# Gate-table fallback row loaded once and broadcast to all partitions through TensorE and three PSUM banks, with the PSUM banks and gate prefills rearranged

A Trainium2 kernel in raw Bass, reviewed for correctness before it was run.

## The reference

~~~python
import numpy as np
import jax
import jax.numpy as jnp
def _softmax(x, axis=-1):
    return jax.nn.softmax(x, axis=axis)
def _gelu(x):
    return jax.nn.gelu(x, approximate=True)
def _silu(x):
    return jax.nn.silu(x)
def _sigmoid(x):
    return jax.nn.sigmoid(x)
def _layernorm(x, axis=-1, eps=1e-05):
    m = jnp.mean(x, axis=axis, keepdims=True)
    v = jnp.var(x, axis=axis, keepdims=True)
    return (x - m) / jnp.sqrt(v + eps)
def _scatter_add(tgt, idx, src, axis=0):
    return tgt.at[idx].add(src)
def _segment_sum(src, seg, n):
    return jax.ops.segment_sum(src, seg, n)
kernel_name = 'mk_rec_standalone_d1_rec_r8_596371'
def setup_inputs(seed: int=0):
    np.random.seed(seed)
    _w = jnp.asarray
    def _rec_inputs():
        import jax
        import jax.numpy as jnp
        _rk = jax.random.key(seed)
        r_state = -0.000928989 + 1.00043 * jax.random.normal(jax.random.fold_in(_rk, 1), (2048, 256), jnp.float32)
        r_token = jax.random.randint(jax.random.fold_in(_rk, 2), (2048,), 49, 31986, jnp.int32)
        return (r_state, r_token)
    r_state, r_token = _rec_inputs()
    def _L0_rec_setup():
        import jax, jax.numpy as jnp
        import numpy as np
        VOCAB = 4000
        HIDDEN = 256
        NLAYERS = 6
        BATCH = 512
        key = jax.random.key(seed)
        k1, k2, k3, k4 = jax.random.split(key, 4)
        state = jax.random.normal(k1, (BATCH, HIDDEN), dtype=jnp.float32)
        token = jax.random.randint(k2, (BATCH,), 0, VOCAB, dtype=jnp.int32)
        ih = jax.random.normal(k3, (NLAYERS, VOCAB, HIDDEN), dtype=jnp.float32) * 0.02
        hh = jax.random.normal(k4, (NLAYERS, HIDDEN, HIDDEN), dtype=jnp.float32) * 0.02
        return {'state': state, 'token': token, 'ih': ih, 'hh': hh}
    _L0_rec_all = _L0_rec_setup()
    _L0_rec_in = {k: v for k, v in _L0_rec_all.items() if k in ('ih', 'hh')}
    del _L0_rec_all
    return {'r_state': r_state, 'r_token': r_token, 'L0_rec_ih': _L0_rec_in['ih'], 'L0_rec_hh': _L0_rec_in['hh']}
def reference(r_state, r_token, L0_rec_ih, L0_rec_hh):
    import jax
    import jax.numpy as jnp
    def _L0_rec_ref(state, token, ih, hh):
        import jax, jax.numpy as jnp
        import numpy as np
        VOCAB = 4000
        HIDDEN = 256
        NLAYERS = 6
        BATCH = 512
        n_layers = ih.shape[0]
        for i in range(n_layers):
            gate = ih[i][token]
            state = jnp.tanh(state + jnp.matmul(state, hh[i]) * gate)
        return state
    y = _L0_rec_ref(r_state, r_token, L0_rec_ih, L0_rec_hh)
    return y
_drawn_inputs = setup_inputs
def setup_inputs(seed=0):
    import zlib
    import numpy as np
    out = dict(_drawn_inputs(seed))
    spreads = {}
    factors = {'L0_rec_ih': 3.854, 'L0_rec_hh': 3.835}
    for name, (base, spread) in spreads.items():
        noise = np.random.default_rng([zlib.crc32(name.encode()), seed]).standard_normal(out[name].shape)
        drawn = base * np.exp(spread * noise) if base else spread * noise
        out[name] = jnp.asarray(drawn.astype(out[name].dtype))
    for name, factor in factors.items():
        out[name] = (out[name] * factor).astype(out[name].dtype)
    return out
~~~

## The kernel before

This version passed the check below.

~~~python
import concourse.bass as bass
from concourse import mybir
from contextlib import ExitStack
def gated_recurrence(nc, token, state_cols, state_rows, weights, gate_rows, out):
    fp32, fp16 = mybir.dt.float32, mybir.dt.float16
    i32, u32 = mybir.dt.int32, mybir.dt.uint32
    ALU = mybir.AluOpType
    ACT = mybir.ActivationFunctionType
    P = 128
    ROWS = token.shape[0]
    LAYERS, _, KC, HID = weights.shape
    VOCAB = gate_rows.shape[0] - (P - 1)
    TILES = ROWS // P
    PAIR = 2
    PAIRS = TILES // PAIR
    LAST = LAYERS - 1
    SPLIT = LAYERS - 1
    order = [(l, q) for l in range(LAYERS) for q in range(PAIRS)]
    at = {lq: i for i, lq in enumerate(order)}
    STEPS = len(order)
    END = STEPS - 1
    DMA_PAIRS = (1, 3, 5, 7)
    LAST_TURN = (LAST - 1, PAIRS - 1)
    TURN_LAG = 3
    HEAD_LAG, HEAD_ROWS_LAG = 3, 1
    REST_LAG, REST_ROWS_LAG = 4, 2
    LAST_ON_DVE = (3, 5, 6, 7)
    WHOLE = 3
    ACT_FILLS = {-1: (4, 6, 9, 11), 0: (13,), 1: (15,)}
    DVE_FILLS = {-1: (3, 5, 7, 8, 10, 12), 0: (14,)}
    GROUPS = ((0, 1), (1, SPLIT))
    SUMS_AT = {0: 0, 2: 1, 3: 2, 4: 3, 5: 4}
    TOTALS_AT = {3: 0, 8: 1}
    HEADS_AT = {3: 0, 9: 1, 17: 2, 25: 3, 33: 4}
    RESTS_AT = {4: 0, 10: 1, 18: 2, 26: 3, 34: 4}
    WARM = 9
    TOP = 14
    STATE_SCALE = float(2 ** 15)
    MANTISSA, BIAS = 23, 127
    INDEX_STEPS, SCALE_STEPS = 3, 4
    LOAD_LAG = 3
    PRODUCTS, TURNED, COPIES = 3, 2, 2
    def by_dma(i):
        return order[i][0] < LAST and order[i][1] in DMA_PAIRS and order[i] != LAST_TURN
    def by_pe(i):
        return order[i][0] < LAST and not by_dma(i)
    def on_pool(i):
        layer, q = order[i]
        return layer > 0 and not (layer == LAST and q in LAST_ON_DVE)
    def pe_turns(i):
        return sum(by_pe(n) for n in range(i + 1))
    def dma_turns(i):
        return sum(by_dma(n) for n in range(i + 1))
    def pool_adds(i):
        return sum(on_pool(n) for n in range(i + 1))
    def vector_adds(i):
        return i + 1 - pool_adds(i)
    def landed(l, q):
        return 16 * (l + 1)
    def cuts(i):
        return [slice(j, j + 1) for j in range(PAIR)] if i == END else [slice(0, PAIR)]
    with ExitStack() as ctx:
        def sb(name, shape, dt):
            return ctx.enter_context(nc.sbuf_tensor(name, shape, dt))
        def ps(name, shape, dt):
            return ctx.enter_context(nc.psum_tensor(name, shape, dt))
        def sem(name):
            return ctx.enter_context(nc.semaphore(name))
        state = sb("state", [P, TILES, HID], fp32)
        first_cols = sb("first_cols", [P, PAIRS, KC, PAIR * P], fp32)
        split_cols = sb("split_cols", [P, PAIRS, 2, PAIR, KC, P], fp16)
        split_rows = sb("split_rows", [P, PAIRS, 2, PAIR, HID], fp16)
        gates = sb("gates", [P, TILES, LAYERS, HID], fp32)
        last_row = sb("last_row", [P, LAYERS * HID], fp32)
        sums = sb("sums", [P, PAIRS, PAIR, HID], fp32)
        w_full = sb("w_full", [P, LAYERS, KC * HID], fp32)
        w_head = sb("w_head", [P, SPLIT, KC * HID], fp16)
        w_rest = sb("w_rest", [P, SPLIT, KC * HID], fp16)
        w_abs = sb("w_abs", [P, KC * HID], fp32)
        w_sum = sb("w_sum", [P, SPLIT], fp32)
        w_total = sb("w_total", [P, SPLIT], fp32)
        w_expo = sb("w_expo", [P, SPLIT], i32)
        w_up = sb("w_up", [P, SPLIT], i32)
        w_down = sb("w_down", [P, SPLIT], i32)
        ones = sb("ones", [P, P], fp32)
        ident = sb("ident", [P, P], fp32)
        tok = sb("tok", [P, TILES], i32)
        wrap = sb("wrap", [P, TILES], fp32)
        tok_wrapped = sb("tok_wrapped", [P, TILES], fp32)
        index = sb("index", [P, TILES], u32)
        limit = sb("limit", [P, 1], i32)
        limit_f = sb("limit_f", [P, 1], fp32)
        products = [ps(f"products{n}", [P, PAIR, HID], fp32) for n in range(PRODUCTS)]
        turned = [ps(f"turned{n}", [P, PAIR, KC, P], fp32) for n in range(TURNED)]
        copies = [ps(f"copies{n}", [P, PAIR, HID], fp32) for n in range(COPIES)]
        spare = ps("spare", [P, PAIR, HID], fp32)
        tok_in = sem("tok_in")
        last_in = sem("last_in")
        w_in = [sem(f"w_in{l}") for l in range(LAYERS)]
        cols_in = [sem(f"cols_in{q}") for q in range(PAIRS)]
        rows_in = [sem(f"rows_in{q}") for q in range(PAIRS)]
        gates_in = [sem(f"gates_in{q}") for q in range(PAIRS)]
        act_filled = sem("act_filled")
        vector_filled = sem("vector_filled")
        ident_zero = sem("ident_zero")
        ident_ready = sem("ident_ready")
        limit_ready = sem("limit_ready")
        ones_ready = sem("ones_ready")
        index_steps = sem("index_steps")
        scale_steps = sem("scale_steps")
        w_sum_ready = sem("w_sum_ready")
        total_ready = sem("total_ready")
        w_head_ready = sem("w_head_ready")
        w_rest_ready = sem("w_rest_ready")
        product_ready = sem("product_ready")
        gated_ready = sem("gated_ready")
        vector_added = sem("vector_added")
        pool_added = sem("pool_added")
        state_ready = sem("state_ready")
        turned_ready = sem("turned_ready")
        turned_in = [sem(f"turned_in{q}") for q in range(PAIRS)]
        copy_ready = sem("copy_ready")
        head_ready = sem("head_ready")
        rest_ready = sem("rest_ready")
        head_rows_ready = sem("head_rows_ready")
        rest_rows_ready = sem("rest_rows_ready")
        stored = sem("stored")
        def pair_rows(t, q):
            return t[:, PAIR * q:PAIR * (q + 1), :]
        def product_bank(i, cut):
            return spare if cut.stop - cut.start < PAIR and cut.start > 0 else products[i % PRODUCTS]
        def turned_bank(i):
            return turned[(pe_turns(i) - 1) % TURNED]
        def copy_bank(i):
            return copies[(dma_turns(i) - 1) % COPIES]
        block = ctx.enter_context(nc.Block())
        @block.sync
        def _(sp):
            def load_cols(q):
                sp.dma_start(first_cols[:, q].rearrange("p c r -> p (c r)"),
                             state_cols[q].rearrange("k c r -> k (c r)")).then_inc(cols_in[q], 16)
            def load_rows(q):
                sp.dma_start(pair_rows(state, q), pair_rows(state_rows, q)).then_inc(rows_in[q], 16)
            def load_weights(l):
                sp.dma_start(w_full[:, l], weights[l].rearrange("p c n -> p (c n)")).then_inc(w_in[l], 16)
            sp.dma_start(tok[:, :], token.rearrange("(p t) -> p t", t=TILES)).then_inc(tok_in, 16)
            sp.dma_start(last_row[:, :], gate_rows[VOCAB - 1:]).then_inc(last_in, 16)
            load_cols(0)
            load_weights(0)
            load_cols(1)
            load_rows(0)
            load_cols(2)
            for i in range(STEPS):
                if i + 3 < PAIRS:
                    sp.wait_ge(product_ready, i + 1)
                    load_cols(i + 3)
                    load_rows(i + 1)
                    load_weights(i + 1)
                elif i + 3 == PAIRS:
                    load_rows(i + 1)
                    load_rows(i + 2)
                if i >= LOAD_LAG and by_dma(i - LOAD_LAG):
                    q = order[i - LOAD_LAG][1]
                    sp.wait_ge(rest_rows_ready, dma_turns(i - LOAD_LAG))
                    sp.dma_start_transpose(split_cols[:, q].rearrange("p s j k r -> p (s j k) r"),
                                           split_rows[:, q].rearrange("p s j n -> p (s j n)")).then_inc(turned_in[q], 16)
            out_v = out.rearrange("(p t) h -> p t h", t=TILES)
            stores = 0
            for i in range(STEPS):
                layer, q = order[i]
                if layer == LAST:
                    for n, cut in enumerate(cuts(i)):
                        stores += 1
                        sp.wait_ge(state_ready, i + 1 + n)
                        sp.dma_start(pair_rows(out_v, q)[:, cut], pair_rows(state, q)[:, cut]).then_inc(stored, 16)
            sp.wait_ge(stored, 16 * stores)
        @block.gpsimd
        def _(pool):
            nc.gpsimd.iota(limit[:, :], pattern=[[0, 1]], base=VOCAB - 1, channel_multiplier=1).then_inc(limit_ready, 1)
            nc.gpsimd.memset(ident[:, :], 0.0).then_inc(ident_zero, 1)
            pool.wait_ge(ident_zero, 1)
            nc.gpsimd.affine_select(out=ident[:, :], in_=ident[:, :], compare_op=ALU.not_equal, fill=1.0,
                                    base=0, pattern=[[-1, P]], channel_multiplier=1).then_inc(ident_ready, 1)
            pool.wait_ge(index_steps, INDEX_STEPS)
            by_act = [t for tiles in ACT_FILLS.values() for t in tiles]
            by_vector = [t for tiles in DVE_FILLS.values() for t in tiles]
            for t in range(TILES):
                offset = bass.IndirectOffsetOnAxis(ap=index[:, t:t + 1], axis=0)
                row = gates[:, t].rearrange("p l h -> p (l h)")
                if t < WHOLE:
                    pool.indirect_dma_start(row, None, gate_rows, offset).then_inc(gates_in[t // PAIR], 16)
                    continue
                if t in by_act:
                    pool.wait_ge(act_filled, by_act.index(t) + 1)
                else:
                    pool.wait_ge(vector_filled, by_vector.index(t) + 1)
                pool.indirect_dma_start(row, None, gate_rows, offset, bounds_check=VOCAB - 1,
                                        oob_is_err=False).then_inc(gates_in[t // PAIR], 16)
            for i in range(STEPS):
                if on_pool(i):
                    q = order[i][1]
                    pool.wait_ge(gated_ready, i + 1)
                    nc.gpsimd.tensor_tensor(sums[:, q], sums[:, q], pair_rows(state, q),
                                            ALU.add).then_inc(pool_added, 1)
        @block.tensor
        def _(pe):
            def first_product(q, j, bank):
                for k in range(KC):
                    last = nc.tensor.matmul(bank[:, j, :], first_cols[:, q, k, j * P:(j + 1) * P],
                                            w_full[:, 0, k * HID:(k + 1) * HID],
                                            start=(k == 0), stop=(k == KC - 1))
                return last
            def split_product(l, q, j, bank):
                terms = [(s, w, k) for k in range(KC) for s, w in ((0, w_head), (0, w_rest), (1, w_head))]
                for n, (s, w, k) in enumerate(terms):
                    last = nc.tensor.matmul(bank[:, j, :], split_cols[:, q, s, j, k, :],
                                            w[:, l - 1, k * HID:(k + 1) * HID],
                                            start=(n == 0), stop=(n == len(terms) - 1))
                return last
            def product(i):
                layer, q = order[i]
                if layer == 0:
                    pe.wait_ge(cols_in[q], 16)
                    if i == 0:
                        pe.wait_ge(w_in[0], 16)
                elif by_dma(at[layer - 1, q]):
                    pe.wait_ge(turned_in[q], landed(layer - 1, q))
                else:
                    pe.wait_ge(rest_ready, pe_turns(at[layer - 1, q]))
                if layer > 0 and q == 0:
                    pe.wait_ge(w_rest_ready, layer)
                if i >= PRODUCTS:
                    pe.wait_ge(gated_ready, i + 1 - PRODUCTS)
                for cut in cuts(i):
                    bank = product_bank(i, cut)
                    for j in range(cut.start, cut.stop):
                        last = first_product(q, j, bank) if layer == 0 else split_product(layer, q, j, bank)
                    last.then_inc(product_ready, 1)
            def turn(i):
                q = order[i][1]
                pe.wait_ge(state_ready, i + 1)
                if pe_turns(i) > TURNED:
                    pe.wait_ge(rest_ready, pe_turns(i) - TURNED)
                for j in range(PAIR):
                    for k in range(KC):
                        last = nc.tensor.transpose(turned_bank(i)[:, j, k, :],
                                                   state[:, PAIR * q + j, k * P:(k + 1) * P], ident[:, :])
                last.then_inc(turned_ready, 1)
            def totals(group):
                lo, hi = GROUPS[group]
                pe.wait_ge(w_sum_ready, hi)
                nc.tensor.matmul(spare[:, 0, lo:hi], ones[:, :], w_sum[:, lo:hi],
                                 start=True, stop=True).then_inc(total_ready, 1)
            pe.wait_ge(ones_ready, 1)
            for _ in range(WARM):
                nc.tensor.matmul(spare[:, 0, 0:P], ones[:, :], ones[:, :], start=True, stop=True)
            pe.wait_ge(ident_ready, 1)
            for i in range(STEPS):
                product(i)
                if i in TOTALS_AT:
                    totals(TOTALS_AT[i])
                if i >= TURN_LAG and by_pe(i - TURN_LAG):
                    turn(i - TURN_LAG)
        @block.scalar
        def _(act):
            def fill(t):
                act.wait_ge(last_in, 16)
                nc.scalar.activation(gates[:, t].rearrange("p l h -> p (l h)"), last_row[:, :],
                                     ACT.Copy).then_inc(act_filled, 1)
            def w_sums(l):
                act.wait_ge(w_in[1 + l], 16)
                if l >= 1:
                    act.wait_ge(w_sum_ready, l)
                nc.scalar.activation(w_abs[:, :], w_full[:, 1 + l, :], ACT.Abs,
                                     accum_out=w_sum[:, l:l + 1]).then_inc(w_sum_ready, 1)
            def w_make_head(l):
                act.wait_ge(scale_steps, (1 if l == 0 else 2) * SCALE_STEPS)
                nc.scalar.activation(w_head[:, l, :], w_full[:, 1 + l, :], ACT.Copy,
                                     scale=w_up[:, :].bitcast(fp32)[:, l:l + 1]).then_inc(w_head_ready, 1)
            def make_head(i):
                q = order[i][1]
                act.wait_ge(turned_ready, pe_turns(i))
                nc.scalar.activation(split_cols[:, q, 0], turned_bank(i)[:, :, :, :], ACT.Copy,
                                     scale=STATE_SCALE).then_inc(head_ready, 1)
            def make_head_rows(i):
                q = order[i][1]
                act.wait_ge(copy_ready, dma_turns(i))
                nc.scalar.activation(split_rows[:, q, 0], copy_bank(i)[:, :, :], ACT.Copy,
                                     scale=STATE_SCALE).then_inc(head_rows_ready, 1)
            def new_state(i):
                q = order[i][1]
                if on_pool(i):
                    act.wait_ge(pool_added, pool_adds(i))
                else:
                    act.wait_ge(vector_added, vector_adds(i))
                for n, cut in enumerate(cuts(i)):
                    if n >= 1:
                        act.wait_ge(vector_added, vector_adds(i) + n)
                    nc.scalar.activation(pair_rows(state, q)[:, cut], sums[:, q, cut], ACT.Tanh).then_inc(state_ready, 1)
                if by_dma(i):
                    if dma_turns(i) > COPIES:
                        act.wait_ge(rest_rows_ready, dma_turns(i) - COPIES)
                    nc.scalar.activation(copy_bank(i)[:, :, :], sums[:, q], ACT.Tanh).then_inc(copy_ready, 1)
            for t in ACT_FILLS[-1]:
                fill(t)
            for i in range(STEPS):
                if i >= HEAD_LAG and by_pe(i - HEAD_LAG):
                    make_head(i - HEAD_LAG)
                if i >= HEAD_ROWS_LAG and by_dma(i - HEAD_ROWS_LAG):
                    make_head_rows(i - HEAD_ROWS_LAG)
                new_state(i)
                for t in ACT_FILLS.get(i, ()):
                    fill(t)
                if i in SUMS_AT:
                    w_sums(SUMS_AT[i])
                if i in HEADS_AT:
                    w_make_head(HEADS_AT[i])
        @block.vector
        def _(dve):
            def fill(t):
                dve.wait_ge(last_in, 16)
                nc.vector.tensor_copy(gates[:, t].rearrange("p l h -> p (l h)"),
                                      last_row[:, :]).then_inc(vector_filled, 1)
            def scales(group):
                lo, hi = GROUPS[group]
                done = group * SCALE_STEPS
                dve.wait_ge(total_ready, group + 1)
                nc.vector.tensor_scalar(w_total[:, lo:hi], spare[:, 0, lo:hi], 2.0 ** -90, None,
                                        ALU.max).then_inc(scale_steps, 1)
                dve.wait_ge(scale_steps, done + 1)
                nc.vector.tensor_scalar(w_expo[:, lo:hi], w_total[:, lo:hi].bitcast(i32), 0x7F800000, None,
                                        ALU.bitwise_and).then_inc(scale_steps, 1)
                dve.wait_ge(scale_steps, done + 2)
                nc.vector.tensor_scalar(w_up[:, lo:hi], w_expo[:, lo:hi], -1.0,
                                        float((2 * BIAS + TOP) << MANTISSA),
                                        ALU.mult, ALU.add).then_inc(scale_steps, 1)
                nc.vector.tensor_scalar(w_down[:, lo:hi], w_expo[:, lo:hi], -float((TOP + 15) << MANTISSA), None,
                                        ALU.add).then_inc(scale_steps, 1)
            def w_make_rest(l):
                dve.wait_ge(w_head_ready, l + 1)
                nc.vector.scalar_tensor_tensor(out=w_rest[:, l, :], in0=w_full[:, 1 + l, :],
                                               scalar=w_up[:, :].bitcast(fp32)[:, l:l + 1], in1=w_head[:, l, :],
                                               op0=ALU.mult, op1=ALU.subtract).then_inc(w_rest_ready, 1)
            def gated(i, n, cut):
                layer, q = order[i]
                dve.wait_ge(product_ready, i + 1 + n)
                if layer == 0:
                    dve.wait_ge(gates_in[q], 16 * PAIR)
                product = product_bank(i, cut)[:, cut]
                g = pair_rows(gates, q)[:, cut, layer, :]
                if layer == 0:
                    nc.vector.tensor_tensor(sums[:, q, cut], product, g, ALU.mult).then_inc(gated_ready, 1)
                else:
                    down = w_down[:, :].bitcast(fp32)[:, layer - 1:layer]
                    nc.vector.scalar_tensor_tensor(out=sums[:, q, cut], in0=product, scalar=down, in1=g,
                                                   op0=ALU.mult, op1=ALU.mult).then_inc(gated_ready, 1)
            def add_state(i, n, cut):
                layer, q = order[i]
                dve.wait_ge(gated_ready, i + 1 + n)
                if layer == 0:
                    dve.wait_ge(rows_in[q], 16)
                nc.vector.tensor_tensor(sums[:, q, cut], sums[:, q, cut], pair_rows(state, q)[:, cut],
                                        ALU.add).then_inc(vector_added, 1)
            def make_rest(i):
                q = order[i][1]
                dve.wait_ge(head_ready, pe_turns(i))
                nc.vector.scalar_tensor_tensor(out=split_cols[:, q, 1], in0=turned_bank(i)[:, :, :, :],
                                               scalar=STATE_SCALE, in1=split_cols[:, q, 0], op0=ALU.mult,
                                               op1=ALU.subtract).then_inc(rest_ready, 1)
            def make_rest_rows(i):
                q = order[i][1]
                dve.wait_ge(head_rows_ready, dma_turns(i))
                nc.vector.scalar_tensor_tensor(out=split_rows[:, q, 1], in0=copy_bank(i)[:, :, :], scalar=STATE_SCALE,
                                               in1=split_rows[:, q, 0], op0=ALU.mult,
                                               op1=ALU.subtract).then_inc(rest_rows_ready, 1)
            nc.vector.memset(ones[:, :], 1.0).then_inc(ones_ready, 1)
            dve.wait_ge(limit_ready, 1)
            nc.vector.tensor_copy(limit_f[:, :], limit[:, :]).then_inc(limit_ready, 1)
            dve.wait_ge(tok_in, 16)
            nc.vector.tensor_scalar(wrap[:, :], tok[:, :], 0.0, float(VOCAB), ALU.is_lt,
                                    ALU.mult).then_inc(index_steps, 1)
            dve.wait_ge(index_steps, 1)
            nc.vector.tensor_tensor(tok_wrapped[:, :], tok[:, :], wrap[:, :], ALU.add).then_inc(index_steps, 1)
            dve.wait_ge(index_steps, 2)
            dve.wait_ge(limit_ready, 2)
            nc.vector.tensor_scalar(index[:, :], tok_wrapped[:, :], 0.0, limit_f[:, 0:1], ALU.max,
                                    ALU.min).then_inc(index_steps, 1)
            for t in DVE_FILLS[-1]:
                fill(t)
            for i in range(STEPS):
                for n, cut in enumerate(cuts(i)):
                    gated(i, n, cut)
                    if n == 0 and i >= REST_LAG and by_pe(i - REST_LAG):
                        make_rest(i - REST_LAG)
                    if n == 0 and i >= REST_ROWS_LAG and by_dma(i - REST_ROWS_LAG):
                        make_rest_rows(i - REST_ROWS_LAG)
                    if not on_pool(i):
                        add_state(i, n, cut)
                for t in DVE_FILLS.get(i, ()):
                    fill(t)
                if i in TOTALS_AT:
                    scales(TOTALS_AT[i])
                if i in RESTS_AT:
                    w_make_rest(RESTS_AT[i])
def kernel(**inputs):
    import numpy as _np
    import concourse.bacc as _bacc
    from concourse import mybir as _mybir
    from concourse.bass_utils import run_bass_kernel_spmd as _run
    state = _np.asarray(inputs["r_state"])
    token = _np.asarray(inputs["r_token"])
    ih = _np.asarray(inputs["L0_rec_ih"])
    hh = _np.asarray(inputs["L0_rec_hh"])
    rows, hid = state.shape
    layers, vocab, _ = ih.shape
    tiles, chunks = rows // 128, hid // 128
    gate_rows = ih.transpose(1, 0, 2).reshape(vocab, layers * hid)
    gate_rows = _np.concatenate([gate_rows, _np.repeat(gate_rows[-1:], 127, axis=0)])
    host = {
        "token": token,
        "state_cols": state.reshape(128, tiles // 2, 2, chunks, 128).transpose(1, 4, 3, 2, 0).reshape(
            tiles // 2, 128, chunks, 256),
        "state_rows": state.reshape(128, tiles, hid),
        "weights": hh.reshape(layers, chunks, 128, hid).transpose(0, 2, 1, 3),
        "gate_rows": gate_rows,
    }
    nc = _bacc.Bacc("TRN2", target_bir_lowering=False, num_devices=1)
    arrays, args = {}, []
    for name, a in host.items():
        a = _np.ascontiguousarray(a)
        arrays[f"in_{name}"] = a
        args.append(nc.dram_tensor(f"in_{name}", a.shape, _mybir.dt.from_np(a.dtype), kind="ExternalInput").ap())
    args.append(nc.dram_tensor("out_0", (rows, hid), _mybir.dt.float32, kind="ExternalOutput").ap())
    gated_recurrence(nc, *args)
    r = _run(nc, [arrays], core_ids=[0])
    return r.results[0]["out_0"]
~~~

## The change

The prefill of the gate tiles needs the last vocabulary row on all 128 partitions. Instead of loading 128 copies from DRAM, the kernel loads one row into a single partition. Three K=1 matmuls against a row of ones spread it over three PSUM banks, and ScalarE and VectorE copy the gate fills from there. Those banks later serve as the second transpose bank, the second copy bank and the spare bank. The warm-up matmuls and the first weight total move to `copies0`, and added waits guard each bank's change of use.

~~~diff
--- before.py
+++ after.py
@@ -24,11 +24,11 @@
     TURN_LAG = 3
     HEAD_LAG, HEAD_ROWS_LAG = 3, 1
     REST_LAG, REST_ROWS_LAG = 4, 2
     LAST_ON_DVE = (3, 5, 6, 7)
-    WHOLE = 3
-    ACT_FILLS = {-1: (4, 6, 9, 11), 0: (13,), 1: (15,)}
-    DVE_FILLS = {-1: (3, 5, 7, 8, 10, 12), 0: (14,)}
+    WHOLE = 2
+    ACT_FILLS = {-1: (3, 5, 7, 9), 0: (11, 13), 1: (15,)}
+    DVE_FILLS = {-1: (2, 4, 6), 0: (8, 10), 1: (12, 14)}
     GROUPS = ((0, 1), (1, SPLIT))
     SUMS_AT = {0: 0, 2: 1, 3: 2, 4: 3, 5: 4}
     TOTALS_AT = {3: 0, 8: 1}
     HEADS_AT = {3: 0, 9: 1, 17: 2, 25: 3, 33: 4}
@@ -70,9 +70,9 @@
         first_cols = sb("first_cols", [P, PAIRS, KC, PAIR * P], fp32)
         split_cols = sb("split_cols", [P, PAIRS, 2, PAIR, KC, P], fp16)
         split_rows = sb("split_rows", [P, PAIRS, 2, PAIR, HID], fp16)
         gates = sb("gates", [P, TILES, LAYERS, HID], fp32)
-        last_row = sb("last_row", [P, LAYERS * HID], fp32)
+        last_row = sb("last_row", [1, LAYERS * HID], fp32)
         sums = sb("sums", [P, PAIRS, PAIR, HID], fp32)
         w_full = sb("w_full", [P, LAYERS, KC * HID], fp32)
         w_head = sb("w_head", [P, SPLIT, KC * HID], fp16)
         w_rest = sb("w_rest", [P, SPLIT, KC * HID], fp16)
@@ -90,13 +90,17 @@
         index = sb("index", [P, TILES], u32)
         limit = sb("limit", [P, 1], i32)
         limit_f = sb("limit_f", [P, 1], fp32)
         products = [ps(f"products{n}", [P, PAIR, HID], fp32) for n in range(PRODUCTS)]
-        turned = [ps(f"turned{n}", [P, PAIR, KC, P], fp32) for n in range(TURNED)]
-        copies = [ps(f"copies{n}", [P, PAIR, HID], fp32) for n in range(COPIES)]
-        spare = ps("spare", [P, PAIR, HID], fp32)
+        turned0 = ps("turned0", [P, PAIR, KC, P], fp32)
+        copies0 = ps("copies0", [P, PAIR, HID], fp32)
+        later = ps("later", [P, 3, PAIR * HID], fp32)
+        turned = [turned0, later[:, 0, :].rearrange("p (j k r) -> p j k r", j=PAIR, k=KC)]
+        copies = [copies0, later[:, 1, :].rearrange("p (j h) -> p j h", j=PAIR)]
+        spare = later[:, 2, :].rearrange("p (j h) -> p j h", j=PAIR)
         tok_in = sem("tok_in")
         last_in = sem("last_in")
+        spread_ready = sem("spread_ready")
         w_in = [sem(f"w_in{l}") for l in range(LAYERS)]
         cols_in = [sem(f"cols_in{q}") for q in range(PAIRS)]
         rows_in = [sem(f"rows_in{q}") for q in range(PAIRS)]
         gates_in = [sem(f"gates_in{q}") for q in range(PAIRS)]
@@ -130,10 +134,15 @@
         def product_bank(i, cut):
             return spare if cut.stop - cut.start < PAIR and cut.start > 0 else products[i % PRODUCTS]
         def turned_bank(i):
             return turned[(pe_turns(i) - 1) % TURNED]
+        def totals_bank(group):
+            return spare if group > 0 else copies0
         def copy_bank(i):
             return copies[(dma_turns(i) - 1) % COPIES]
+        def all_filled(engine):
+            engine.wait_ge(act_filled, sum(len(tiles) for tiles in ACT_FILLS.values()))
+            engine.wait_ge(vector_filled, sum(len(tiles) for tiles in DVE_FILLS.values()))
         block = ctx.enter_context(nc.Block())
         @block.sync
         def _(sp):
             def load_cols(q):
@@ -143,9 +152,9 @@
                 sp.dma_start(pair_rows(state, q), pair_rows(state_rows, q)).then_inc(rows_in[q], 16)
             def load_weights(l):
                 sp.dma_start(w_full[:, l], weights[l].rearrange("p c n -> p (c n)")).then_inc(w_in[l], 16)
             sp.dma_start(tok[:, :], token.rearrange("(p t) -> p t", t=TILES)).then_inc(tok_in, 16)
-            sp.dma_start(last_row[:, :], gate_rows[VOCAB - 1:]).then_inc(last_in, 16)
+            sp.dma_start(last_row[:, :], gate_rows[VOCAB - 1:VOCAB]).then_inc(last_in, 16)
             load_cols(0)
             load_weights(0)
             load_cols(1)
             load_rows(0)
@@ -240,21 +249,29 @@
                 q = order[i][1]
                 pe.wait_ge(state_ready, i + 1)
                 if pe_turns(i) > TURNED:
                     pe.wait_ge(rest_ready, pe_turns(i) - TURNED)
+                elif pe_turns(i) == TURNED:
+                    all_filled(pe)
                 for j in range(PAIR):
                     for k in range(KC):
                         last = nc.tensor.transpose(turned_bank(i)[:, j, k, :],
                                                    state[:, PAIR * q + j, k * P:(k + 1) * P], ident[:, :])
                 last.then_inc(turned_ready, 1)
             def totals(group):
                 lo, hi = GROUPS[group]
                 pe.wait_ge(w_sum_ready, hi)
-                nc.tensor.matmul(spare[:, 0, lo:hi], ones[:, :], w_sum[:, lo:hi],
+                if group > 0:
+                    all_filled(pe)
+                nc.tensor.matmul(totals_bank(group)[:, 0, lo:hi], ones[:, :], w_sum[:, lo:hi],
                                  start=True, stop=True).then_inc(total_ready, 1)
             pe.wait_ge(ones_ready, 1)
             for _ in range(WARM):
-                nc.tensor.matmul(spare[:, 0, 0:P], ones[:, :], ones[:, :], start=True, stop=True)
+                nc.tensor.matmul(copies0[:, 0, 0:P], ones[:, :], ones[:, :], start=True, stop=True)
+            pe.wait_ge(last_in, 16)
+            for n in range(3):
+                nc.tensor.matmul(later[:, n, :], ones[0:1, :], last_row[:, n * PAIR * HID:(n + 1) * PAIR * HID],
+                                 start=True, stop=True).then_inc(spread_ready, 1)
             pe.wait_ge(ident_ready, 1)
             for i in range(STEPS):
                 product(i)
                 if i in TOTALS_AT:
@@ -263,11 +280,11 @@
                     turn(i - TURN_LAG)
         @block.scalar
         def _(act):
             def fill(t):
-                act.wait_ge(last_in, 16)
-                nc.scalar.activation(gates[:, t].rearrange("p l h -> p (l h)"), last_row[:, :],
-                                     ACT.Copy).then_inc(act_filled, 1)
+                act.wait_ge(spread_ready, 3)
+                nc.scalar.activation(gates[:, t].rearrange("p l h -> p (l h)"),
+                                     later[:, :, :].rearrange("p b n -> p (b n)"), ACT.Copy).then_inc(act_filled, 1)
             def w_sums(l):
                 act.wait_ge(w_in[1 + l], 16)
                 if l >= 1:
                     act.wait_ge(w_sum_ready, l)
@@ -299,8 +316,12 @@
                     nc.scalar.activation(pair_rows(state, q)[:, cut], sums[:, q, cut], ACT.Tanh).then_inc(state_ready, 1)
                 if by_dma(i):
                     if dma_turns(i) > COPIES:
                         act.wait_ge(rest_rows_ready, dma_turns(i) - COPIES)
+                    elif dma_turns(i) == COPIES:
+                        all_filled(act)
+                    else:
+                        act.wait_ge(scale_steps, 1)
                     nc.scalar.activation(copy_bank(i)[:, :, :], sums[:, q], ACT.Tanh).then_inc(copy_ready, 1)
             for t in ACT_FILLS[-1]:
                 fill(t)
             for i in range(STEPS):
@@ -317,16 +338,16 @@
                     w_make_head(HEADS_AT[i])
         @block.vector
         def _(dve):
             def fill(t):
-                dve.wait_ge(last_in, 16)
+                dve.wait_ge(spread_ready, 3)
                 nc.vector.tensor_copy(gates[:, t].rearrange("p l h -> p (l h)"),
-                                      last_row[:, :]).then_inc(vector_filled, 1)
+                                      later[:, :, :].rearrange("p b n -> p (b n)")).then_inc(vector_filled, 1)
             def scales(group):
                 lo, hi = GROUPS[group]
                 done = group * SCALE_STEPS
                 dve.wait_ge(total_ready, group + 1)
-                nc.vector.tensor_scalar(w_total[:, lo:hi], spare[:, 0, lo:hi], 2.0 ** -90, None,
+                nc.vector.tensor_scalar(w_total[:, lo:hi], totals_bank(group)[:, 0, lo:hi], 2.0 ** -90, None,
                                         ALU.max).then_inc(scale_steps, 1)
                 dve.wait_ge(scale_steps, done + 1)
                 nc.vector.tensor_scalar(w_expo[:, lo:hi], w_total[:, lo:hi].bitcast(i32), 0x7F800000, None,
                                         ALU.bitwise_and).then_inc(scale_steps, 1)
~~~

## The check

The check is the build for the chip, then a run in the instruction-level simulator with its race detector on. The run must end, and the outputs must be finite and agree with the reference within bounds. The ways it can end:

A. it passes
B. a data race: two accesses to the same memory (SBUF, PSUM or DRAM) that nothing orders, a PSUM bank conflict among them
C. a semaphore race: a wait that different increments can meet, or an increment or clear that is not ordered with a wait and can change what the wait sees
D. deadlock or hang: instructions wait on each other for ever, whether the build finds the cycle, the simulator stops, or the run times out
E. NaN or inf turns up in an output or on the way
F. wrong values: finite, but they differ from the reference by more than the check allows
G. a read of memory that was never written or still holds another tile's data, or an access out of bounds
H. the build refuses the kernel: no space, an operand or instruction that the hardware rules do not allow, or a check of the builder such as low-precision accumulation
I. the chip stops the program with an error

## The review, before the run

**PSUM space and shapes.** `products` takes three banks, `turned0` and `copies0` one each, and `later` takes 3 × 2 KiB, which makes eight. Each spread matmul writes 512 fp32, exactly one bank, with K=1 on both operands. The rearranged views keep the shapes their users expect. Safe.

**Spread.** PE waits `last_in` at 16 and gives three increments. Both `fill` functions wait `spread_ready` at 3. Multiplying by 1.0 with a single contraction row should keep the values. Safe.

**Fill counts.** `ACT_FILLS` holds 4+2+1 = 7 tiles and `DVE_FILLS` holds 3+2+2 = 7. Together with `WHOLE = 2` they cover tiles 0 to 15 once. Pool's `by_act.index(t) + 1` and `by_vector.index(t) + 1` follow issue order. All fills are issued by the end of step 1 on both engines. Safe.

**Reuse of `later`.** The second PE turn, the second copy and `totals(1)` each call `all_filled` before the bank's first new write. This closes read-before-overwrite on all three banks.

**Concurrent reads of `later`.** ACT and DVE both read the same three banks after the same wait, and nothing orders them against each other. Read against read is no value hazard. The Trainium skill's page "PSUM — Partial Sum Buffer" does count two engines reading one bank and quadrant together as a collision. A detector that models this would report it early, so this is the second risk.

**Reuse of `copies0`.** This place deserves the least trust. `totals_bank(0)` is `copies0`, and so is `copy_bank` for the first DMA turn. ACT must not overwrite it before DVE has read the total, so `new_state` gained `else: act.wait_ge(scale_steps, 1)`. The memory order is right, but the program order has to allow it.

- `DMA_PAIRS` starts at 1, so `by_dma(1)` is true and `dma_turns(1)` is 1. The `else` branch is therefore taken at ACT step 1.
- `scale_steps` is incremented only inside `scales`. `TOTALS_AT = {3: 0, 8: 1}` puts `scales(0)` at the end of DVE step 3.
- Earlier in DVE step 3, `REST_ROWS_LAG` = 2 and `by_dma(1)` call `make_rest_rows(1)`. It executes `dve.wait_ge(head_rows_ready, 1)`.
- `head_rows_ready` first rises in ACT's `make_head_rows(1)`, at ACT step 2 (`HEAD_ROWS_LAG` = 1). That call needs `copy_ready` at 1, which comes from the very activation behind ACT's step 1 wait.

The loop is closed. ACT at step 1 needs `scale_steps` ≥ 1 from DVE. DVE at step 3, before `scales(0)`, needs `head_rows_ready` ≥ 1 from ACT. Both streams are in order, so neither can pass.

DVE does get that far. Products 0 to 2 need no `gated_ready`, and product 3 needs only 1. `vector_added` reaches 2, so ACT's tanh for step 1 runs and ACT then stops with `state_ready` at 2. At DVE step 2, `by_dma(0)` is false, so nothing stops DVE earlier.

PE issues `totals(0)` after product 3, so `total_ready` is 1 and DVE never consumes it. PE then stops at step 5 in `turn(2)`, which wants `state_ready` ≥ 3. SP stops at `rest_rows_ready` ≥ 1, and Pool waits for `act_filled` ≥ 7. No engine can release another.

In the earlier version the total sat in `spare`, apart from the copy banks, so the first copy had no such wait and DVE step 3 could finish.

**Numerics and uninitialised reads.** The arithmetic of the recurrence is unchanged. Each fill still lands before its bounds-checked gather. No new fault is visible here.

Chances: A 0.01, B 0.10, C 0.01, D 0.83, E 0.005, F 0.01, G 0.005, H 0.025, I 0.005.
Forecast: D.

## The result

The version failed with a data race.

~~~text
PsumBankConflict: PSUM bank conflict (core 0): Activation READ(later) and the earlier DVE READ(later) both use PSUM bank 5, partitions 0-31, and nothing orders them: the earlier instruction is DVE instruction #8 and engine Activation is only synchronized with DVE instructions through #1. Two engines may not access one 2048-byte PSUM bank within the same 32-partition quadrant at the same time, reads included and whether or not their bytes overlap (here partitions 0-127 on DVE and 0-127 on Activation): the bank is one single-ported RAM per partition and the hardware does not arbitrate. On trn2 the NEFF runs to completion and NRT reports TRAINIUM_NC_ERROR_TYPE_PSUM_COLLISION (NRT_EXEC_COMPLETED_WITH_ERR, code 1004), a colliding read can return corrupted data and a colliding Activation or DVE write is mostly dropped; measured for every pairing of a PE write, an Activation read or write and a DVE read or write in one block, clean across quadrants and across banks. Order the two with a semaphore wait, or put them on different banks. (neuron-cc's scheduler fences such pairs, in a pass concourse does not run; Tile serializes the accesses to each PSUM bank.)
Prior Instruction I-1315 : DVE TensorCopy wait:S[spread_ready]>=3 out=[dt.float32@gates_set+9216:[[24576, 128], [1, 1536]]] in=[dt.float32@later_set:[[1536, 128], [1, 1536]]]  update:S[vector_filled]++1
Current Instruction I-1044 : ACT Activation wait:S[spread_ready]>=3 out=[dt.float32@gates_set+4608:[[24576, 128], [1, 1536]]] in=[dt.float32@later_set:[[1536, 128], [1, 1536]], 0, 1, 0] func=ActivationFunctionType.Copy  update:S[act_filled]++1
~~~

## The repair

A later version passed the same check. Against the failing version:

~~~diff
--- before.py
+++ after.py
@@ -26,11 +26,12 @@
     REST_LAG, REST_ROWS_LAG = 4, 2
     LAST_ON_DVE = (3, 5, 6, 7)
     WHOLE = 2
-    ACT_FILLS = {-1: (3, 5, 7, 9), 0: (11, 13), 1: (15,)}
-    DVE_FILLS = {-1: (2, 4, 6), 0: (8, 10), 1: (12, 14)}
+    ACT_FILLS = {-1: (2, 4, 6, 8), 0: (10, 12), 1: (14,)}
+    DVE_FILLS = {-1: (3, 5, 7), 0: (9, 11), 1: (13, 15)}
     GROUPS = ((0, 1), (1, SPLIT))
     SUMS_AT = {0: 0, 2: 1, 3: 2, 4: 3, 5: 4}
     TOTALS_AT = {3: 0, 8: 1}
+    SCALES_AT = {2: 0, 8: 1}
     HEADS_AT = {3: 0, 9: 1, 17: 2, 25: 3, 33: 4}
     RESTS_AT = {4: 0, 10: 1, 18: 2, 26: 3, 34: 4}
     WARM = 9
@@ -71,8 +72,9 @@
         split_cols = sb("split_cols", [P, PAIRS, 2, PAIR, KC, P], fp16)
         split_rows = sb("split_rows", [P, PAIRS, 2, PAIR, HID], fp16)
         gates = sb("gates", [P, TILES, LAYERS, HID], fp32)
-        last_row = sb("last_row", [1, LAYERS * HID], fp32)
+        last_rows = sb("last_rows", [P, LAYERS * HID], fp32)
         sums = sb("sums", [P, PAIRS, PAIR, HID], fp32)
+        last_row = sums[0:1, PAIRS - LAYERS // PAIR:].rearrange("p q j h -> p (q j h)")
         w_full = sb("w_full", [P, LAYERS, KC * HID], fp32)
         w_head = sb("w_head", [P, SPLIT, KC * HID], fp16)
         w_rest = sb("w_rest", [P, SPLIT, KC * HID], fp16)
@@ -100,6 +102,7 @@
         tok_in = sem("tok_in")
         last_in = sem("last_in")
         spread_ready = sem("spread_ready")
+        last_rows_ready = sem("last_rows_ready")
         w_in = [sem(f"w_in{l}") for l in range(LAYERS)]
         cols_in = [sem(f"cols_in{q}") for q in range(PAIRS)]
         rows_in = [sem(f"rows_in{q}") for q in range(PAIRS)]
@@ -140,7 +143,6 @@
         def copy_bank(i):
             return copies[(dma_turns(i) - 1) % COPIES]
         def all_filled(engine):
-            engine.wait_ge(act_filled, sum(len(tiles) for tiles in ACT_FILLS.values()))
             engine.wait_ge(vector_filled, sum(len(tiles) for tiles in DVE_FILLS.values()))
         block = ctx.enter_context(nc.Block())
         @block.sync
@@ -153,7 +155,7 @@
             def load_weights(l):
                 sp.dma_start(w_full[:, l], weights[l].rearrange("p c n -> p (c n)")).then_inc(w_in[l], 16)
             sp.dma_start(tok[:, :], token.rearrange("(p t) -> p t", t=TILES)).then_inc(tok_in, 16)
-            sp.dma_start(last_row[:, :], gate_rows[VOCAB - 1:VOCAB]).then_inc(last_in, 16)
+            sp.dma_start(last_row, gate_rows[VOCAB - 1:VOCAB]).then_inc(last_in, 16)
             load_cols(0)
             load_weights(0)
             load_cols(1)
@@ -281,9 +283,9 @@
         @block.scalar
         def _(act):
             def fill(t):
-                act.wait_ge(spread_ready, 3)
-                nc.scalar.activation(gates[:, t].rearrange("p l h -> p (l h)"),
-                                     later[:, :, :].rearrange("p b n -> p (b n)"), ACT.Copy).then_inc(act_filled, 1)
+                act.wait_ge(last_rows_ready, 3)
+                nc.scalar.activation(gates[:, t].rearrange("p l h -> p (l h)"), last_rows[:, :],
+                                     ACT.Copy).then_inc(act_filled, 1)
             def w_sums(l):
                 act.wait_ge(w_in[1 + l], 16)
                 if l >= 1:
@@ -339,7 +341,6 @@
         @block.vector
         def _(dve):
             def fill(t):
-                dve.wait_ge(spread_ready, 3)
                 nc.vector.tensor_copy(gates[:, t].rearrange("p l h -> p (l h)"),
                                       later[:, :, :].rearrange("p b n -> p (b n)")).then_inc(vector_filled, 1)
             def scales(group):
@@ -406,6 +407,10 @@
             dve.wait_ge(limit_ready, 2)
             nc.vector.tensor_scalar(index[:, :], tok_wrapped[:, :], 0.0, limit_f[:, 0:1], ALU.max,
                                     ALU.min).then_inc(index_steps, 1)
+            for n in range(3):
+                dve.wait_ge(spread_ready, n + 1)
+                nc.vector.tensor_copy(last_rows[:, n * PAIR * HID:(n + 1) * PAIR * HID],
+                                      later[:, n, :]).then_inc(last_rows_ready, 1)
             for t in DVE_FILLS[-1]:
                 fill(t)
             for i in range(STEPS):
@@ -419,8 +424,8 @@
                         add_state(i, n, cut)
                 for t in DVE_FILLS.get(i, ()):
                     fill(t)
-                if i in TOTALS_AT:
-                    scales(TOTALS_AT[i])
+                if i in SCALES_AT:
+                    scales(SCALES_AT[i])
                 if i in RESTS_AT:
                     w_make_rest(RESTS_AT[i])
 def kernel(**inputs):
~~~

## Which parts matter

Each of these was run through the same check:

- the repair without its part at lines 29 to 30 (from `ACT_FILLS = {-1: (3, 5, 7, 9), 0: (11, 13), 1: (15,)}`) of the failing version: passed the check
- the repair without its part at lines 156 to 156 (from `sp.dma_start(last_row[:, :], gate_rows[VOCAB - 1:VOCAB]).then_inc(last`) of the failing version: passed the check
- the repair without its part at lines 409 to 423 (from `for t in DVE_FILLS[-1]:`) of the failing version: read memory that it had not written, or went out of bounds ("RuntimeError: Attempt to read data for psum tensor later (id: 6) accessed memory that's uninitialized")
- only the part of the repair at lines 29 to 30 (from `ACT_FILLS = {-1: (3, 5, 7, 9), 0: (11, 13), 1: (15,)}`) of the failing version: failed with a data race, as before
- only the part of the repair at lines 34 to 76 (from `HEADS_AT = {3: 0, 9: 1, 17: 2, 25: 3, 33: 4}`) of the failing version: failed with a data race, as before
- only the part of the repair at lines 103 to 143 (from `w_in = [sem(f"w_in{l}") for l in range(LAYERS)]`) of the failing version: failed with a data race, as before

## Why

**The fault.** Two engines read the same three PSUM banks with nothing between them. ScalarE's `fill` does `act.wait_ge(spread_ready, 3)` and then copies all of `later`. VectorE's `fill` does `dve.wait_ge(spread_ready, 3)` and then also copies all of `later`. Both waits order the reads after TensorE's three spread matmuls. Neither orders one reader against the other. In the earlier version both engines read `last_row`, which was in SBUF, so moving the source to PSUM created the conflict.

**The message, counted out.** A gate tile is 6 × 256 = 1536 elements. The offset 9216 is therefore tile 6, the third fill in `DVE_FILLS[-1]`, and 4608 is tile 3, the first in `ACT_FILLS[-1]`.

VectorE issues five instructions before its fills: the memset of `ones`, `limit_f`, `wrap`, `tok_wrapped` and `index`. Tile 6 is thus instruction #8. ScalarE has heard from VectorE only through TensorE: `pe.wait_ge(ones_ready, 1)` precedes the spread matmuls, which raise `spread_ready`. That covers VectorE's #1, the memset, as the message says. With three banks in `products` and one each in `turned0` and `copies0`, `later` begins at bank 5.

Both fills come before the engines' step loops, so the conflict is met early.

**What removes it.** The repair leaves `later` with one reader during the fills. VectorE copies each bank into the SBUF tensor `last_rows` and raises `last_rows_ready`. ScalarE's `fill` now waits `last_rows_ready` at 3 and reads `last_rows`. `all_filled` then needs only `vector_filled`, since ScalarE's fills no longer touch those banks. This cures the sharing and does not merely quiet the checker.

**What the partial runs show.**
- Leaving out the new assignment of tiles in `ACT_FILLS` and `DVE_FILLS` still passed, and that part alone kept the race. It has nothing to do with the cure.
- Leaving out the respelling of the `last_row` DMA destination still passed.
- The part with `SCALES_AT` and the new tensors, and the part with the semaphore and `all_filled`, each failed alone with the race.
- Leaving out the part with the `last_rows` copies gave a read of uninitialised `later`. The repair also drops the `spread_ready` wait from VectorE's `fill`, and the new copy loop is what now holds that wait. This run shows that the part is needed, but not by way of the collision.

ScalarE's changed `fill` was not isolated by a run. The message and the code single it out.

**A second fault by the code (not run).** In the failing version ScalarE, after its tanh at step 1, waits `scale_steps` ≥ 1. VectorE first raises it in `scales(0)`, at the end of its step 3. Earlier in that step `make_rest_rows(1)` waits for `head_rows_ready`. That is raised by ScalarE's `make_head_rows(1)` at step 2, behind the step 1 wait. `SCALES_AT = {2: 0, 8: 1}` moves `scales(0)` ahead of that wait and opens the cycle. The conflict ended the run first. The run without the `scales` call change also dropped the `last_rows` copies, so no run shown isolates this cycle.

**Also unsettled.** Whether placing `last_row` over `sums` is needed was not isolated. By the declared sizes SBUF is within about 1 KiB of the usable 208 KiB, so another 6144 bytes per partition would not fit (not run).

## On a chip

It would do harm: the Trainium skill's page "PSUM — Partial Sum Buffer" reports a ScalarE read overlapping a VectorE read of one bank and quadrant as measured on trn2, with status 1004 and mostly wrong data in the colliding reads. Wrong fills would stay in the gates wherever the clamped index exceeds `VOCAB - 1`, because the bounds-checked gather skips those rows. The hang read from the code would also keep the kernel from finishing there, but no run shows it.

## The review in hindsight

The review named the actual cause and chose another letter. Its paragraph on concurrent reads says that nothing orders the two engines, and cites the rule that two readers collide. It then set the point aside with "A detector that models this would report it early, so this is the second risk."

Whether the detector models it was left open, though the check's own list puts "a PSUM bank conflict among them" under the data race. "Read against read is no value hazard" was also wrong: the page it cites says that colliding reads return wrong data.

The order of events favoured the race before any run. The first fills stand before the step loops, while the deadlock needs ScalarE at step 1 and VectorE at step 3. The deadlock trace agrees with the code, and the repair moves `scales(0)` out of that cycle. But it was a later fault, and the question was which comes first.

## What to carry to other kernels

When a shared source moves from SBUF to PSUM, list every engine that reads it: two readers of one bank and quadrant need an order between them, even if neither writes. A wait that both readers make on the producer does not order them against each other. One engine can evacuate the bank to SBUF once and the others can read that copy after waiting on its semaphore. When two faults are found, place both in program order before saying which one shows first.
